# A change to a kernel

A Trainium2 kernel in raw Bass. Each change is traced through the code before it is run; then its result is given, and at the end why.

## The inputs

The reference program's inputs, by name, type and shape:

~~~text
x: float32 [8, 256, 1024]
itok_B_2_6: int32 [8]
itok_B_1_7: int32 [8]
L0_cond_W_gate: float32 [2752, 1024]
L0_cond_W_up: float32 [2752, 1024]
L0_cond_W_down: float32 [1024, 2752]
L0_cond_A_gate: float32 [1, 16, 16, 1024]
L0_cond_B_gate: float32 [1, 16, 2752, 16]
L0_cond_A_up: float32 [1, 16, 16, 1024]
L0_cond_B_up: float32 [1, 16, 2752, 16]
L0_cond_A_down: float32 [1, 16, 16, 2752]
L0_cond_B_down: float32 [1, 16, 1024, 16]
L1_cond_weight: float32 [1024, 1024]
L1_cond_bias: float32 [1024]
L1_cond_lora_a_weights: float32 [8, 16, 1024]
L1_cond_lora_b_weights: float32 [8, 1024, 16]
L1_cond_scaling_factors: float32 [8]
~~~

## The kernel

This version passes the check below. Parts that the changes do not touch are left out, as marked.

~~~python
from contextlib import ExitStack
import concourse.bass as bass
from concourse import mybir
F32 = mybir.dt.float32
F32R = mybir.dt.float32r
ACT = mybir.ActivationFunctionType
ALU = mybir.AluOpType
P = 128
Q = 32
NQ = P // Q
KT = 8
KP = KT // 2
# ... lines 13 to 17 left out
USES = {"P1": ["A11"], "P2": ["A12"], "P3": ["S4"], "P4": ["A22"], "P5": ["S1"], "P6": ["S2"], "P7": ["S3"],
        "N": ["N"], "C": ["S"], "D": [], "A0": [], "A1": [], "E11": [], "E21": [], "E12": [], "E22": [],
        "c1": ["A11"], "c": ["A12"], "d1": ["A21"], "d": ["A22"]}
MOVES = {"P1": "B11", "P2": "B21", "P3": "B22", "P4": "T4", "P5": "T1", "P6": "T2", "P7": "T3"}
PLAIN = 2
REGIONS = ["B11", "B21", "T2", "B22", "T1", "T3", "T4"]
def build(nc, x, l0_index, l1_index, w_gate, w_up, w_down, a_gate, b_gate, a_up, b_up, a_down, b_down,
# ... lines 25 to 40 left out
    with ExitStack() as ctx:
# ... lines 42 to 98 left out
        bias = at("bias", 209472, [P, KT])
        scale_row, pick, pick_half, pick_scale = (at(n, 209504 + 32 * j, [Q, NB]) for j, n in enumerate(
            ("scale_row", "pick", "pick_half", "pick_scale")))
        t_mask = at("t_mask", 209632, [P, 2])
        ps = [ctx.enter_context(nc.psum_tensor(f"ps{j}", [P, T], F32)) for j in range(4)]
        def bank(z, name):
            i = "abcd".index(name)
            return ps[2 * z + i // 2][:, (i % 2) * TT:(i % 2 + 1) * TT]
        def x_slot(kq, name):
            part = xt[kq][:, :, :].rearrange("p (j e) t -> p j e t", e=2)
            row, col = int(name[1]) - 1, int(name[2]) - 1
            return part[:, :, row, col * TT:(col + 1) * TT]
        def x_source(name, kq):
            if name == "T1":
                return xs[0][:, :, :]
            if name == "T2":
                return xs[1 - kq][:, :, :]
            if name == "T3":
                return x_slot(0, ("B12", "B22")[kq])
            if name == "T4":
                return x_slot(0, ("B21", "B11")[kq])
            return x_slot(kq, name)
        def x_home(name, kq, l):
            return XR[name][:, l, 2 * kq:2 * kq + 2, :]
        class Order:
            def __init__(self, name, names):
                self.sem = sem(name)
                self.names = list(names)
                self.value = {n: i + 1 for i, n in enumerate(self.names)}
                assert len(self.value) == len(self.names)
                self.so_far = 0
            def up(self, name):
                assert self.names[self.so_far] == name, (self.names[self.so_far], name)
                self.so_far += 1
                return self.sem
            def after(self, name):
                return self.value[name]
        def full(U):
            return U // UNITS * FULL + min(U % UNITS + 1, FULL) if U >= 0 else 0
        def half_tile(U):
            return U % UNITS == FULL
        def plain(U):
            return U % UNITS < PLAIN
        def seven(U):
            return U // UNITS * (FULL - PLAIN) + min(max(U % UNITS + 1 - PLAIN, 0), FULL - PLAIN) if U >= 0 else 0
        def seven_half(U):
            return U // UNITS * (UNITS - PLAIN) + max(U % UNITS + 1 - PLAIN, 0) if U >= 0 else 0
        def seven_before(U):
            V = U - 1
            while V >= 0 and (plain(V) or half_tile(V)):
                V -= 1
            return V
        def summed_before(U):
            V = U - 1
            while V >= 0 and plain(V):
                V -= 1
            return V
        def stages_of(u):
            if u == 0:
                return ["c1", "c", "d1", "d", "A0", "A1"]
# ... lines 159 to 165 stand in the diff
        def c11_stage(U):
            return (U, "E11" if plain(U) else "P2")
        def last_stage(U):
            return (U, "E22" if plain(U) else stages_of(U % UNITS)[-1])
        STAGES = []
        for U in range(ALL):
            for s in stages_of(U % UNITS):
                STAGES += [(U - 1, e) for e in ("E11", "E21", "E12", "E22")] if s == "first" else [(U, s)]
        pe_a = Order("pe_a", STAGES)
        ITEMS = [(U, item, s) for U, s in STAGES for item in USES[s]]
        w_at = {(U, item): n for n, (U, item, _) in enumerate(ITEMS)}
        w_hi, w_lo = sem("w_hi"), sem("w_lo")
        first_full = {"G": sem("first_gate"), "U": sem("first_up")}
        x_first_full = {n: sem(f"x_first_full{n}") for n in (2, 4, 6)}
        raw_full = [sem(f"raw_full{j}") for j in range(RAW)]
        tg_full, tu_full = sem("tg_full"), sem("tu_full")
        s_ready = [sem(f"s{j + 1}_ready") for j in range(4)]
        ag_turned, b_turned, bf_hi, bf_lo = (sem(n) for n in ("ag_turned", "b_turned", "bf_hi", "bf_lo"))
        ag_hi, ag_lo = sem("ag_hi"), sem("ag_lo")
        p1_done, silu1_done, silu2_done = (sem(n) for n in ("p1_done", "silu1_done", "silu2_done"))
        q_done, v_done, c22_done, c22d_done, c21_done, c12_done, act1_done, act2_done = (sem(n) for n in (
            "q_done", "v_done", "c22_done", "c22d_done", "c21_done", "c12_done", "act1_done", "act2_done"))
        act_stored = [sem(f"act_stored{c}") for c in range(2)]
        t_kept, t_hi, t_lo, mask_set = (sem(n) for n in ("t_kept", "t_hi", "t_lo", "mask_set"))
        indices_loaded, bias_loaded, scale_loaded, zeros_set, pick_set, pick_ready = (sem(n) for n in (
            "indices_loaded", "bias_loaded", "scale_loaded", "zeros_set", "pick_set", "pick_ready"))
        spilled = sem("spilled")
        SPILL_UNITS = [3, 4, 5, 6, 9, 10, 11, 12]
        def raw_order():
            order = [("x", 0, 0), ("x", 0, 1), ("Ag", 0, 0)]
            for U in range(ALL):
                h, u = divmod(U, UNITS)
                if u == 0:
                    if h == 1:
                        order += [("x", 1, 6), ("x", 1, 7)]
                    order += [("Ag", h, 1), ("G", U + 1), ("b", h, 0), ("U", U + 1)]
                    continue
                if u < FULL:
                    order.append(("G", U + 1))
                if u < FULL - 1:
                    order.append(("U", U + 1))
                if u < FULL and u % 2:
                    order.append(("b", h, (u + 1) // 2))
                if u in SPILL_UNITS:
                    order.append(("y", h, SPILL_UNITS.index(u)))
                if h == 0 and u in (18, 19):
                    order += [("x", 1, 2 * (u - 18) + j) for j in range(2)]
                if h == 0 and u == FULL - 1:
                    order += [("G", U + 2), ("x", 1, 4), ("x", 1, 5)]
                if h == 0 and u == FULL:
                    order += [("U", U + 1), ("Ag", 1, 0)]
                if h == 1 and u == FULL - 1:
                    order += [("D", 0, 0)]
                if h == 1 and u == FULL:
                    order += [("D", 0, 1)]
            for bb in range(BLOCKS):
                if bb < BLOCKS - 1:
                    order += [("D", bb + 1, 0), ("D", bb + 1, 1)]
                if bb == BLOCKS - 3:
# ... lines 225 to 242 left out
        for n, item in enumerate(RAW_ORDER):
# ... lines 244 to 282 left out
        T_ORDER = [i for i in RAW_ORDER if i[0] in ("D", "Bd", "Al", "Wo")]
# ... lines 284 to 342 left out
        def item_places(item, g):
            src = turned[t_at[item] % 2]
            ks = slice(4 * g, 4 * g + 4)
            if item[0] == "D":
# ... lines 347 to 378 left out
        def store_out(eng, m, c, qs=range(NQ)):
# ... lines 380 to 388 left out
        def _(eng):
# ... lines 390 to 397 left out
            def turn_tile(item):
# ... lines 399 to 404 left out
                if kind == "G":
                    if U > 0:
                        wait_w_low(eng, U - 1, "A12")
                        if seven_half(U - 1):
                            eng.wait_ge(s_ready[1], seven_half(U - 1))
# ... lines 410 to 412 left out
                else:
                    if U > 0:
                        wait_w_low(eng, U - 2 if half_tile(U - 1) else U - 1, "A22")
# ... lines 416 to 427 left out
                    name = {1: "S", 2: "N"}[i] if half_tile(V_) else f"S{i}"
                    wait_w_low(eng, V_, name)
            def sums(U, which):
                a11, a12 = parts(TG)
                a21, a22 = parts(TU)
                s1, s2, s3, s4 = (s[:, :, :] for s in s_sum)
                for i in which:
                    s_home_free(U, i)
                    if i == 1:
                        eng.wait_ge(tg_full, U + 1)
                        eng.wait_ge(tu_full, full(U))
                        if seven_half(U - 1):
                            eng.wait_ge(s_ready[1], seven_half(U - 1))
                        V.tensor_tensor(s1, a21, a22, ALU.add).then_inc(s_ready[0], 1)
                    elif i == 2:
                        if seven(U - 1):
                            eng.wait_ge(s_ready[3], seven(U - 1))
                        eng.wait_ge(s_ready[0], seven_half(U))
                        V.tensor_tensor(s2, s1, a11, ALU.subtract).then_inc(s_ready[1], 1)
                    elif i == 3:
                        V.tensor_tensor(s3, a11, a21, ALU.subtract).then_inc(s_ready[2], 1)
                    else:
                        eng.wait_ge(s_ready[1], seven_half(U))
                        V.tensor_tensor(s4, a12, s2, ALU.subtract).then_inc(s_ready[3], 1)
            def sums_half_tile(U):
# ... lines 453 to 455 left out
                eng.wait_ge(s_ready[1], seven_half(U - 1))
# ... lines 457 to 460 left out
            def turn_x(item):
# ... lines 462 to 474 left out
                elif h == 1 and n == 4:
                    wait_stage(eng, FULL - 1, "P4")
# ... lines 477 to 544 left out
            def add_q(U):
                eng.wait_ge(p1_done, seven_half(U))
                eng.wait_ge(act2_done, U)
                wait_stage(eng, U, "P6")
                V.tensor_tensor(qbuf[:, :], p1buf[:, :], bank(U % 2, "b"), ALU.add).then_inc(q_done, 1)
            def add_v(U):
                wait_stage(eng, U, "P7")
                eng.wait_ge(act_stored[1], 16 * U)
                V.tensor_tensor(vbuf[:, :], p1buf[:, :], bank(U % 2, "b"), ALU.add).then_inc(v_done, 1)
                eng.wait_ge(v_done, seven_half(U))
                V.tensor_tensor(vbuf[:, :], vbuf[:, :], bank(U % 2, "c"), ALU.add).then_inc(c22_done, 1)
            def add_v_third(U):
                wait_stage(eng, U, "P5")
                eng.wait_ge(act_stored[1], 16 * U)
                eng.wait_ge(q_done, seven_half(U))
                V.tensor_tensor(vbuf[:, :], qbuf[:, :], bank(U % 2, "c"), ALU.add).then_inc(v_done, 1)
            def add_c22_third(U):
                wait_stage(eng, U, "P7")
                eng.wait_ge(v_done, seven_half(U))
                V.tensor_tensor(vbuf[:, :], vbuf[:, :], bank(U % 2, "b"), ALU.add).then_inc(c22_done, 1)
            def add_c22(U):
                wait_stage(eng, U, "D")
                eng.wait_ge(c22_done, seven(U))
                V.tensor_tensor(vbuf[:, :], vbuf[:, :], bank(U % 2, "d"), ALU.add).then_inc(c22d_done, 1)
            def first_act(U):
                wait_stage(eng, U, "P4")
# ... lines 571 to 576 left out
            def add_c12(U):
                wait_stage(eng, U, "P3")
                eng.wait_ge(q_done, seven_half(U))
                V.tensor_tensor(qbuf[:, :], qbuf[:, :], bank(U % 2, "c"), ALU.add).then_inc(c12_done, 1)
            def second_act(U):
                rows = slice(0, HC if half_tile(U) else P)
                eng.wait_ge(silu2_done, U + 1)
                if half_tile(U):
                    eng.wait_ge(v_done, seven_half(U))
# ... lines 586 to 590 left out
                eng.wait_ge(silu1_done, U + 1)
                eng.wait_ge(act_stored[0], 16 * U)
                V.tensor_tensor(c21buf[:, :], s1buf[:, :], bank(U % 2, "b"), ALU.mult).then_inc(act1_done, 1)
            def plain_act2(U):
                wait_stage(eng, U, "E22")
                eng.wait_ge(silu2_done, U + 1)
                eng.wait_ge(act_stored[1], 16 * U)
                V.tensor_tensor(vbuf[:, :], qbuf[:, :], bank(U % 2, "d"), ALU.mult).then_inc(act2_done, 1)
            def half_tile_first(U):
                c11 = bank(U % 2, "a")
                eng.wait_ge(silu1_done, U + 1)
                eng.wait_ge(act_stored[0], 16 * U)
                V.tensor_tensor(c21buf[0:HC, :], s1buf[0:HC, :], c11[HC:P, :], ALU.mult).then_inc(act1_done, 1)
            def half_tile_second(U):
                c = bank(U % 2, "c")
                wait_stage(eng, U, "C")
                eng.wait_ge(p1_done, seven_half(U))
                eng.wait_ge(act2_done, U)
                V.tensor_tensor(qbuf[0:HC, :], p1buf[0:HC, :], c[0:HC, :], ALU.add).then_inc(q_done, 1)
                eng.wait_ge(act_stored[1], 16 * U)
                V.tensor_tensor(vbuf[0:HC, :], p1buf[HC:P, :], c[HC:P, :], ALU.add).then_inc(v_done, 1)
            def first_unit(U):
                h = U // UNITS
                if h == 0:
                    turn_x(("x", 0, 4))
                    turn_x(("x", 0, 5))
                    turn_ag(("Ag", 0, 0))
                else:
                    second_act(U - 1)
                x_low(h, "B11", 1)
                turn_x(("x", h, 6))
                turn_x(("x", h, 7))
                x_low(h, "B12", 1)
                turn_ag(("Ag", h, 1))
                turn_tile(("G", U + 1))
                x_sum(h, "T1", 0)
                x_sum(h, "T2", 0)
                turn_b(("b", h, 0))
                turn_tile(("U", U + 1))
                x_low(h, "T1", 0)
                x_sum(h, "T1", 1)
                b_low(U)
                x_low(h, "T2", 0)
                for p in range(2):
                    for w in range(2):
                        t_low(h, p, w)
                b_low(U + 1)
                x_low(h, "T1", 1)
                x_sum(h, "T2", 1)
            def second_unit(U):
                h = U // UNITS
                turn_tile(("G", U + 1))
                turn_tile(("U", U + 1))
                sums(U + 1, (1, 2))
                x_low(h, "T2", 1)
                plain_act1(U - 1)
                plain_act2(U - 1)
                x_sum(h, "T3", 0)
                x_sum(h, "T3", 1)
                turn_b(("b", h, 1))
# ... lines 651 to 657 stand in the diff
            def third_unit(U):
# ... lines 659 to 677 stand in the diff
                    second_act(U - 1)
                add_q(U)
                turn_tile(("G", U + 1))
                if u + 1 < FULL:
                    turn_tile(("U", U + 1))
                if u % 2:
                    turn_b(("b", h, (u + 1) // 2))
                if u + 1 < FULL:
# ... lines 686 to 694 stand in the diff
                b_low(U + 1)
                first_act(U)
                if h == 0 and u in (18, 19):
                    for j in range(2):
                        turn_x(("x", 1, 2 * (u - 18) + j))
                if h == 0 and u == FULL - 1:
                    turn_tile(("G", U + 2))
                if h == 1 and u == FULL - 1:
                    turn_item(("D", 0, 0))
                add_c12(U)
                if h == 0 and u == FULL - 1:
                    turn_x(("x", 1, 4))
                    turn_x(("x", 1, 5))
            def last_unit(U):
                h = U // UNITS
                second_act(U - 1)
                if h == 0:
                    turn_tile(("U", U + 1))
                    x_low(1, "B12", 0)
                    x_low(1, "B11", 0)
                    x_low(1, "B21", 0)
                    turn_ag(("Ag", 1, 0))
                    half_tile_first(U)
                else:
                    turn_item(("D", 0, 1))
                    half_tile_first(U)
                    turn_ad(0)
                half_tile_second(U)
            def turn_item(item):
                n = t_at[item]
                src = take(item)
                dst = turned[n % 2]
                if n == 0:
                    wait_w_low(eng, ALL - 2, "A22")
                    eng.wait_ge(s_ready[2], seven(ALL - 1))
                elif n == 1:
                    wait_w_low(eng, ALL - 1, "A12")
                    for i in range(2):
                        eng.wait_ge(s_ready[i], seven_half(ALL - 1))
                    eng.wait_ge(s_ready[3], seven(ALL - 1))
                else:
                    earlier = T_ORDER[n - 2]
                    if earlier[0] == "Bd":
                        eng.wait_ge(bd_lo, earlier[1] + 1)
                    else:
                        eng.wait_ge(it_lo.sem, it_lo.after(earlier))
                if item[0] == "D":
                    if item[1] < BLOCKS - 1:
                        V.transpose(dst[:, :].rearrange("p (c g i) -> p c g i", c=2, g=16),
                                    src[:, :].rearrange("p (g c i) -> p c g i", g=16, c=2)).then_inc(it_turned, 1)
                    else:
                        V.transpose(dst[:, :], src[:, :]).then_inc(it_turned, 1)
                elif item[0] == "Bd":
                    V.transpose(dst[0:Q, :].rearrange("p (i j) -> p j i", j=Q),
                                src[0:Q, :].rearrange("p (b j r) -> p j b r", b=2, r=R)).then_inc(it_turned, 1)
                elif item[0] == "Al":
                    V.transpose(dst[:, :].rearrange("p (k w i) -> p w k i", k=KT, w=4),
                                src[:, :].rearrange("p (w k i) -> p w k i", k=KT, w=4)).then_inc(it_turned, 1)
                else:
# ... lines 754 to 827 left out
            def down_block(bb):
                for n, s in enumerate(s for s in B_CLOSE if s[0] == bb):
                    add_down(s)
                    if n == 2:
                        turn_item(("D", bb + 1, 0))
                    elif n == 4:
                        turn_item(("D", bb + 1, 1))
# ... lines 835 to 963 left out
            turn_tile(("U", 0))
# ... lines 965 to 988 left out
        def _(sp):
# ... lines 990 to 1108 left out
            def load_acc(pr, k):
                wait_stage(sp, ALL - 1, ("P1" if k < 4 else "P2") if pr == 0 else "C")
                sp.dma_start(acc[pr][:, k, :], xt_d[k, :, pr * T:(pr + 1) * T]).then_inc(acc_loaded[pr][k], 16)
            for item in RAW_ORDER:
# ... lines 1113 to 1139 left out
                elif kind == "D":
                    load_down(item)
                    bb = item[1]
                    if item == ("D", 0, 0):
                        load_act(0)
                        load_act(1)
                    elif item == ("D", 1, 1):
# ... lines 1147 to 1169 left out
        def _(eng):
# ... lines 1171 to 1180 left out
            def w_high(U, item):
                n = w_at[U, item]
                assert n == made[0]
                made[0] += 1
                if n >= RING:
                    earlier, _, stage_ = ITEMS[n - RING]
                    wait_stage(eng, earlier, stage_)
                if item in ("A11", "A12"):
                    eng.wait_ge(tg_full, U + 1)
                elif item in ("A21", "A22"):
                    eng.wait_ge(tu_full, full(U))
                elif item in ("S", "S1", "N", "S2"):
                    eng.wait_ge(s_ready["SN".index(item) if len(item) == 1 else int(item[1]) - 1], seven_half(U))
                else:
                    eng.wait_ge(s_ready[int(item[1]) - 1], seven(U))
                src, hi, _ = w_places(U, item)
                A.activation(hi, src, ACT.Copy).then_inc(w_hi, 1)
            def ag_high(h, p):
                eng.wait_ge(ag_turned, 2 * h + p + 1)
                if h == 1:
                    for item in (("S3", "S4") if p == 0 else ("N", "S")):
# ... lines 1202 to 1205 left out
            X_FREE = {"B11": (FULL, "P1"), "B21": (FULL, "P2"), "T2": (FULL, "C"), "B22": (FULL, "C"),
                      "T1": (FULL - 1, "P5"), "B12": (FULL - 1, "P7"), "T4": (FULL - 1, "P4")}
# ... lines 1208 to 1221 left out
            def copy_p1(U):
                wait_stage(eng, U, "P1")
# ... lines 1224 to 1233 left out
            def silu_second(U):
                rows = slice(0, HC if half_tile(U) else P)
                if half_tile(U):
                    eng.wait_ge(q_done, seven_half(U))
# ... lines 1238 to 1261 left out
                    wait_stage(eng, *last_stage(U - 2))
                for w in range(2):
                    if u == FULL:
                        A.activation(Bf[u % 2][:, w, :, (1 - w) * HC:(2 - w) * HC], zeros[:, :, :], ACT.Copy)
                    for r in BF_HI[w]:
                        rows = slice(r * Q, (r + 1) * Q)
                        src, home, _ = b_places(u, w, slice(w * Q, (w + 1) * Q), rows, rows)
                        last = A.activation(home, src, ACT.Copy)
                last.then_inc(bf_hi, 1)
            def t_keep(h, p):
                wait_stage(eng, h * UNITS, f"A{p}")
                eng.wait_ge(mask_set, NQ)
                if h == 1:
                    eng.wait_ge(act2_done, UNITS)
                for b in range(2):
                    cols = slice(b * NS, (b + 1) * NS)
                    A.activation(tw[:, p, cols], bank(1, "dc"[p])[:, cols], ACT.Copy, scale=t_mask[:, b:b + 1]
                                 ).then_inc(t_kept, 1)
            def t_high(h, p):
                cols = slice(p * TT, (p + 1) * TT)
                eng.wait_ge(t_kept, 4 * h + 2 * p + 2)
                for w in range(2):
                    if h == 1:
                        wait_stage(eng, FULL, "C")
                    A.activation(Tm[w][TM_HI[w], cols], tw[TM_HI[w], p, :], ACT.Copy)
                    A.activation(Tm[w][TM_AGAIN[w], cols], tw[2 * w * Q:(2 * w + 1) * Q, p, :], ACT.Copy
                                 ).then_inc(t_hi, 1)
            def first_unit(U):
                h = U // UNITS
                if h == 1:
                    x_high(h, "B22", 0)
                    silu_second(U - 1)
                x_high(h, "B11", 1)
                ag_high(h, 0)
                x_high(h, "B21", 1)
                if h == 1:
                    store_act(U - 1)
                x_high(h, "B12", 1)
                x_high(h, "B22", 1)
                ag_high(h, 1)
                w_high(U + 1, "A11")
                w_high(U + 1, "A12")
                x_high(h, "T1", 0)
                x_high(h, "T2", 0)
                w_high(U + 1, "A21")
                w_high(U + 1, "A22")
                b_high(U)
                x_high(h, "T1", 1)
                for p in range(2):
                    t_keep(h, p)
                for p in range(2):
                    t_high(h, p)
                b_high(U + 1)
            def second_unit(U):
                h = U // UNITS
                silu_first(U - 1)
                silu_plain(U - 1)
                x_high(h, "T2", 1)
                w_high(U + 1, "A11")
                silu_first(U)
# ... lines 1322 to 1340 stand in the diff
                b_high(U + 1)
                w_high(U + 1, "S2")
                w_high(U + 1, "S1")
                w_high(U + 1, "S3")
            def unit(U):
                h, u = divmod(U, UNITS)
                if not plain(U - 1):
                    silu_second(U - 1)
                copy_p1(U)
                w_high(U, "A12")
                store_act(U - 1)
                w_high(U, "A22")
                w_high(U, "S4")
                if u == FULL - 1:
                    if h == 1:
                        act_high(0, 0)
                w_high(U + 1, "A11")
                b_high(U + 1)
                if u == FULL - 1:
                    if h == 0:
                        x_high(1, "B12", 0)
                    else:
                        act_high(1, 0)
                if u < FULL - 1:
                    w_high(U + 1, "S2")
                    silu_first(U)
                    w_high(U + 1, "S1")
                    w_high(U + 1, "S3")
                else:
                    silu_first(U)
                    w_high(U + 1, "N")
                    w_high(U + 1, "A12")
                    if h == 1:
                        item_high(("D", 0, 0))
                    w_high(U + 1, "S")
                if u in (SPILL_UNITS[3], SPILL_UNITS[7]):
                    spill(h, SPILL_UNITS.index(u) // 4)
            def last_unit(U):
                h = U // UNITS
                if h == 1:
                    silu_second(U - 1)
                copy_p1(U)
                if h == 0:
                    silu_second(U - 1)
                    w_high(U + 1, "A11")
                    x_high(1, "B11", 0)
                else:
                    item_high(("D", 0, 1))
                store_act(U - 1)
                silu_first(U)
                if h == 0:
                    w_high(U + 1, "A12")
                    x_high(1, "B21", 0)
                    w_high(U + 1, "A21")
                    w_high(U + 1, "A22")
                else:
                    ad_high(0)
                    act_high(0, 1)
            def act_high(t, pr):
                cols = slice(pr * T, (pr + 1) * T)
                eng.wait_ge(stage_loaded[t % 2], 16 * (t // 2 + 1))
                if t == 0:
                    wait_stage(eng, ALL - 2, "P5")
                elif t == 1:
                    wait_stage(eng, ALL - 2, "P7")
# ... lines 1406 to 1417 left out
            def item_high(item):
                eng.wait_ge(it_turned, t_at[item] + 1)
                if item[0] == "D":
                    bb = item[1]
                    if bb == 0:
                        wait_stage(eng, ALL - 2, "P4")
                    elif bb == 1:
                        wait_w_low(eng, ALL - 1, "S")
                        eng.wait_ge(v_done, seven_half(ALL - 1))
# ... lines 1427 to 1502 left out
            w_high(0, "A11")
            w_high(0, "A12")
            x_high(0, "B11", 0)
            x_high(0, "B21", 0)
            w_high(0, "A21")
            w_high(0, "A22")
# ... lines 1509 to 1529 left out
            for bb in range(BLOCKS - 1):
                act_high(2 * bb + 1, 1)
                act_high(2 * bb + 2, 0)
                item_high(("D", bb + 1, 0))
                item_high(("D", bb + 1, 1))
# ... lines 1535 to 1572 left out
                    item_high(("Wo", k + 2))
                if k % 2:
                    store_out(eng, m, 0)
                    if m < 2 * KT - 1:
                        store_out(eng, m, 1)
                    else:
                        store_out(eng, m, 1, range(2, NQ))
                if pr == 1 and k + 2 < KT:
                    bo_high(k + 2)
            for c in range(2):
                eng.wait_ge(out_stored[c], KT * NQ * 16)
        @block.gpsimd
        def _(eng):
            G = nc.gpsimd
            for q in range(NQ):
                eng.dma_start(bias[q * Q:(q + 1) * Q, :],
                              bias_in.rearrange("(q k i) -> q i k", q=NQ, k=KT)[q],
                              allow_slow_non_contiguous=True).then_inc(bias_loaded, 16)
            eng.memset(zeros[:, :, :], 0.0).then_inc(zeros_set, 1)
            eng.memset(pick[:, :], 1.0).then_inc(pick_set, 1)
            eng.wait_ge(pick_set, 1)
            parity = pick[:, :].rearrange("p (w b) -> p w b", b=2)
            eng.affine_select(out=parity[:, :, 0], in_=parity[:, :, 0], compare_op=ALU.is_ge, fill=0.0,
                              base=R - 1, pattern=[[0, 4]], channel_multiplier=-1).then_inc(pick_set, 1)
            eng.affine_select(out=parity[:, :, 1], in_=parity[:, :, 1], compare_op=ALU.is_ge, fill=0.0,
                              base=-R, pattern=[[0, 4]], channel_multiplier=1).then_inc(pick_set, 1)
            eng.wait_ge(pick_set, 3)
            G.tensor_scalar(pick_half[:, :], pick[:, :], 0.5, None, ALU.mult).then_inc(pick_ready, 1)
            made = [0]
            def w_low(U, item):
                n = w_at[U, item]
                assert n == made[0]
                made[0] += 1
                eng.wait_ge(w_hi, n + 1)
                src, hi, low = w_places(U, item)
                G.tensor_tensor(low, src, hi.bitcast(F32), ALU.subtract).then_inc(w_lo, 1)
            def x_low(h, name, kq):
                eng.wait_ge(x_hi.sem, x_hi.after((h, name, kq)))
                G.tensor_tensor(x_home(name, kq, 1), x_source(name, kq), x_home(name, kq, 0).bitcast(F32),
                                ALU.subtract).then_inc(x_lo_p.up((h, name, kq)), 1)
            def ag_low(h, p):
                eng.wait_ge(ag_hi, 2 * h + p + 1)
                G.tensor_tensor(AG[p][:, :, :, 1, :], ts[:, :].rearrange("p (k w r) -> p k w r", k=KT, w=2),
                                AG[p][:, :, :, 0, :].bitcast(F32), ALU.subtract).then_inc(ag_lo, 1)
            def first_unit(U):
                h = U // UNITS
                if h == 0:
                    for item in ("A11", "A12", "A21", "A22"):
                        w_low(U, item)
                else:
                    w_low(U, "A21")
                    w_low(U, "A22")
                x_low(h, "B22", 0)
                ag_low(h, 0)
                x_low(h, "B21", 1)
                x_low(h, "B22", 1)
                ag_low(h, 1)
                for item in ("A11", "A12", "A21", "A22"):
                    w_low(U + 1, item)
            def second_unit(U):
# ... lines 1633 to 1639 stand in the diff
            def act_low(t, pr):
                cols = slice(pr * T, (pr + 1) * T)
                eng.wait_ge(act_hi.sem, act_hi.after((t, pr)))
                G.tensor_tensor(acts[t % 3][:, 1, cols], stage[t % 2][:, cols],
                                acts[t % 3][:, 0, cols].bitcast(F32), ALU.subtract
                                ).then_inc(act_lo.up((t, pr)), 1)
            def item_low(item):
                for g in range(2):
                    eng.wait_ge(it_hi.sem, it_hi.after((item, g)))
                    src, hi, low = item_places(item, g)
                    last = G.tensor_tensor(low, src, hi.bitcast(F32), ALU.subtract)
                last.then_inc(it_lo.up(item), 1)
            def ad_low(bb):
                eng.wait_ge(ad_hi, bb + 1)
                G.tensor_tensor(Ad[bb % 2][:, :, :, 1, :], Ad_turned[:, :, :, :],
                                Ad[bb % 2][:, :, :, 0, :].bitcast(F32), ALU.subtract).then_inc(ad_lo, 1)
            def x1_low(pr, k):
                eng.wait_ge(x1_hi, pr * KT + k + 1)
                G.tensor_tensor(X1lo[pr][:, k, :], acc[pr][:, k, :],
                                X1hi[pr][k // 4][:, k % 4, :].bitcast(F32), ALU.subtract).then_inc(x1_lo_p, 1)
            for U in range(ALL):
                h, u = divmod(U, UNITS)
                if u == 0:
                    first_unit(U)
                elif u < PLAIN:
                    second_unit(U)
                elif u == PLAIN:
                    third_unit(U)
                elif u < FULL - 1:
                    for item in ("A12", "A22", "S4"):
                        w_low(U, item)
                    for item in ("A11", "S2", "S1", "S3"):
                        w_low(U + 1, item)
                elif u == FULL - 1:
                    for item in ("A12", "A22", "S4"):
                        w_low(U, item)
                    for item in ("A11", "N", "A12", "S"):
                        w_low(U + 1, item)
                elif h == 0:
                    w_low(U + 1, "A11")
                    w_low(U + 1, "A12")
            act_low(0, 0)
            act_low(1, 0)
            item_low(("D", 0, 0))
            item_low(("D", 0, 1))
            ad_low(0)
            act_low(0, 1)
            for bb in range(BLOCKS - 1):
                act_low(2 * bb + 1, 1)
                act_low(2 * bb + 2, 0)
                item_low(("D", bb + 1, 0))
                item_low(("D", bb + 1, 1))
                ad_low(bb + 1)
                act_low(2 * bb + 2, 1)
                if bb < BLOCKS - 2:
                    act_low(2 * bb + 3, 0)
            for k in range(KT):
                x1_low(0, k)
            item_low(("Wo", 0))
            item_low(("Wo", 1))
# ... lines 1700 to 1707 left out
        def _(eng):
# ... lines 1709 to 1724 left out
            def stage_p(U, name, dst, start=True):
                item = USES[name][0]
                wait_w_low(eng, U, item)
                if U % UNITS == PLAIN:
                    for kq in range(2):
                        wait_x_low(eng, U // UNITS, MOVES[name], kq)
                return product(U, item, MOVES[name], dst, start=start)
            def up(U, name, last):
                last.then_inc(pe_a.up((U, name)), 1)
# ... lines 1734 to 1741 left out
            def free_c(U):
                at_least(c12_done, seven(U - 2))
                at_least(v_done, seven_half(U - 2))
# ... lines 1745 to 1752 left out
            def a_product(U, p, kq):
                h = U // UNITS
                dst = bank(1, "dc"[p])
                if kq == 0:
                    at_least(c22d_done, seven(U - 1))
                    at_least(v_done, seven_half(U - 1))
# ... lines 1759 to 1793 left out
                        for j in range(2):
                            matmul(dst, ring[w_at[0, item] % RING][:, wl, j, :], XR[region][:, xl, j, :],
                                   start=(wl, xl, e, j) == (0, 0, 0, 0))
            def first_unit(U):
                a, b, c, d = (bank(U % 2, n) for n in "abcd")
                free_a(U)
                if U == 0:
                    very_first(a)
                else:
                    plain_part(U, "a", a, 1, 1, 0)
                free_b(U)
                plain_part(U, "b", b, 2, 1, 0)
                free_c(U)
                plain_part(U, "c", c, 1, 2, 0)
                free_d(U)
                plain_part(U, "d", d, 2, 2, 0)
                a_product(U, 0, 0)
                plain_part(U, "a", a, 1, 1, 1)
                plain_part(U, "b", b, 2, 1, 1)
                chunk2(U, "c", c, 1, range(2, KP), False)
                chunk2(U, "d", d, 2, range(2, KP), False)
                up(U, "A0", a_product(U, 0, 1))
                a_product(U, 1, 0)
                up(U, "A1", a_product(U, 1, 1))
            def first_adapters(U):
                a, b, c, d = (bank(U % 2, n) for n in "abcd")
                up(U, "E11", adapter(U, 0, 0, a))
                up(U, "E21", adapter(U, 1, 0, b))
                up(U, "E12", adapter(U, 0, 1, c))
                up(U, "E22", adapter(U, 1, 1, d))
            def chunk1(U, dst, row):
                for e in range(2):
                    item = f"A{row}{e + 1}"
                    wait_w_low(eng, U, item)
                    product(U, item, f"B{e + 1}1", dst, start=(e == 0), stop=False)
            def second_unit(U):
                a, b, c, d = (bank(U % 2, n) for n in "abcd")
                free_a(U)
                chunk1(U, a, 1)
                free_b(U)
                chunk1(U, b, 2)
                first_adapters(U - 1)
                up(U, "E11", adapter(U, 0, 0, a))
                up(U, "E21", adapter(U, 1, 0, b))
                free_c(U)
                chunk2(U, "c", c, 1, range(KP), True)
                up(U, "E12", adapter(U, 0, 1, c))
                free_d(U)
                chunk2(U, "d", d, 2, range(KP), True)
                up(U, "E22", adapter(U, 1, 1, d))
            def third_unit(U):
                a, b, c, d = (bank(U % 2, n) for n in "abcd")
                free_a(U)
                up(U, "P1", stage_p(U, "P1", a))
                free_b(U)
                up(U, "P6", stage_p(U, "P6", b))
                free_c(U)
                up(U, "P5", stage_p(U, "P5", c))
                eng.wait_ge(p1_done, seven_half(U))
                stage_p(U, "P2", a, start=False)
# ... lines 1854 to 1864 stand in the diff
            def unit(U):
                a, b, c, d = (bank(U % 2, n) for n in "abcd")
                free_a(U)
                up(U, "P1", stage_p(U, "P1", a))
                free_b(U)
                up(U, "P6", stage_p(U, "P6", b))
                free_c(U)
                up(U, "P5", stage_p(U, "P5", c))
                eng.wait_ge(q_done, seven_half(U))
                up(U, "P7", stage_p(U, "P7", b, start=False))
                eng.wait_ge(p1_done, seven_half(U))
                stage_p(U, "P2", a, start=False)
                up(U, "P2", adapter(U, 0, 0, a))
                free_d(U)
                up(U, "D", adapter(U, 1, 1, d, start=True))
                eng.wait_ge(v_done, seven_half(U))
                stage_p(U, "P4", b, start=False)
                up(U, "P4", adapter(U, 1, 0, b))
                eng.wait_ge(c22_done, seven(U))
                stage_p(U, "P3", c, start=False)
                up(U, "P3", adapter(U, 0, 1, c))
            def last_unit(U):
                a, b, c, d = (bank(U % 2, n) for n in "abcd")
                free_a(U)
                up(U, "P1", stage_p(U, "P1", a))
                free_c(U)
                wait_w_low(eng, U, "N")
                up(U, "N", product(U, "N", "T2", c))
                eng.wait_ge(p1_done, seven_half(U))
                stage_p(U, "P2", a, start=False)
                adapter(U, 0, 0, a)
                up(U, "P2", adapter(U, 1, 0, a))
                wait_w_low(eng, U, "S")
                product(U, "S", "B22", c, start=False)
                adapter(U, 0, 1, c)
                up(U, "C", adapter(U, 1, 1, c))
            def tok(p):
                return slice(p * TT, (p + 1) * TT)
            def open_pair(s):
                earlier = before_in_pair[s]
                if earlier is not None:
                    eng.wait_ge(b_added.sem, b_added.after(earlier))
                elif pair_of[s] < 2:
                    eng.wait_ge(silu1_done, ALL - 1)
                    eng.wait_ge(c21_done, seven(ALL - 1))
                    eng.wait_ge(c12_done, seven(ALL - 1))
                    eng.wait_ge(c22d_done, seven(ALL - 1))
                elif pair_of[s] == 2:
                    eng.wait_ge(act1_done, ALL)
                else:
                    eng.wait_ge(v_done, seven_half(ALL - 1))
                return ps[pair_of[s]]
            def tiles_there(bb, pr):
                for t in (2 * bb, 2 * bb + 1):
                    if t < FULL:
                        eng.wait_ge(act_lo.sem, act_lo.after((t, pr)))
                    else:
                        eng.wait_ge(last_lo, pr + 1)
            def down_tile(dst, s, c, stop):
                bb, k, pr = s
                act = acts[(2 * bb + c) % 3]
                for wl, xl in THREE:
                    if s == (0, 0, 0) and c == 0 and wl == 1:
                        for e in range(2):
                            eng.wait_ge(it_lo.sem, it_lo.after(("D", 0, e)))
# ... lines 1930 to 1963 left out
            def down_block(bb):
                for e in range(2):
                    if bb == 0:
                        eng.wait_ge(it_hi.sem, it_hi.after((("D", 0, e), 1)))
                    else:
                        eng.wait_ge(it_lo.sem, it_lo.after(("D", bb, e)))
# ... lines 1970 to 1981 left out
            def last_block(bb):
                for e in range(2):
                    eng.wait_ge(it_lo.sem, it_lo.after(("D", bb, e)))
# ... lines 1985 to 2099 left out
~~~

## The check

Each version is built for the chip and then run in the instruction-level simulator with its race detector on. The run must end, and the outputs must be finite and agree with the reference within bounds. A version can fail by a data race, a semaphore race, a deadlock, NaN or inf, wrong values, a read of memory that it has not written, or a refusal by the build. The simulator fills memory that was never written with NaN and refuses most reads of bytes that still belong to an earlier tile.

## Change 1, to the kernel above

~~~diff
--- before.py
+++ after.py
@@ -159,7 +159,7 @@
             if u < PLAIN:
                 return ["first", "E11", "E21", "c1", "c", "E12", "d1", "d", "E22"]
             if u == PLAIN:
-                return ["P1", "P6", "P5", "P2", "D", "P3", "P7", "P4"]
+                return ["P1", "P6", "P5", "P2", "D", "P7", "P3", "P4"]
             if u == FULL:
                 return ["P1", "N", "P2", "C"]
             return ["P1", "P6", "P5", "P7", "P2", "D", "P4", "P3"]
@@ -651,7 +651,7 @@
                 plain_act1(U)
                 x_sum(h, "T4", 0)
                 x_sum(h, "T4", 1)
-                sums(U + 1, (4,))
+                sums(U + 1, (3,))
                 plain_act2(U)
                 b_low(U + 1)
                 x_low(h, "T3", 0)
@@ -659,19 +659,19 @@
                 h = U // UNITS
                 add_q(U)
                 x_low(h, "T3", 1)
-                sums(U, (3,))
+                sums(U, (4,))
                 add_v_third(U)
                 x_low(h, "T4", 0)
                 x_low(h, "T4", 1)
+                add_c22_third(U)
+                add_c22(U)
                 turn_tile(("G", U + 1))
                 turn_tile(("U", U + 1))
                 sums(U + 1, (1, 2))
-                add_c22_third(U)
-                add_c22(U)
+                add_c12(U)
                 sums(U + 1, (3, 4))
                 b_low(U + 1)
                 first_act(U)
-                add_c12(U)
             def unit(U):
                 h, u = divmod(U, UNITS)
                 if not plain(U - 1):
@@ -686,9 +686,9 @@
                     sums(U + 1, (1, 2, 3))
                 else:
                     sums_half_tile(U + 1)
+                add_v(U)
                 if u in SPILL_UNITS:
                     turn_x(("y", h, SPILL_UNITS.index(u)))
-                add_v(U)
                 if u + 1 < FULL:
                     sums(U + 1, (4,))
                 add_c22(U)
@@ -1322,19 +1322,19 @@
                 store_act(U - 1)
                 w_high(U + 1, "S2")
                 silu_plain(U)
+                w_high(U + 1, "S1")
                 b_high(U + 1)
-                w_high(U + 1, "S1")
                 x_high(h, "T3", 0)
                 x_high(h, "T3", 1)
                 w_high(U + 1, "A12")
             def third_unit(U):
                 h = U // UNITS
                 copy_p1(U)
-                w_high(U, "S4")
+                w_high(U, "S3")
                 store_act(U - 1)
                 x_high(h, "T4", 0)
                 x_high(h, "T4", 1)
-                w_high(U, "S3")
+                w_high(U, "S4")
                 w_high(U, "A22")
                 silu_first(U)
                 w_high(U + 1, "A11")
@@ -1633,7 +1633,7 @@
                 for item in ("A11", "S2", "S1", "A12"):
                     w_low(U + 1, item)
             def third_unit(U):
-                for item in ("S4", "S3", "A22"):
+                for item in ("S3", "S4", "A22"):
                     w_low(U, item)
                 for item in ("A11", "S2", "S1", "S3"):
                     w_low(U + 1, item)
@@ -1854,11 +1854,11 @@
                 up(U, "P2", adapter(U, 0, 0, a))
                 free_d(U)
                 up(U, "D", adapter(U, 1, 1, d, start=True))
+                eng.wait_ge(q_done, seven_half(U))
+                up(U, "P7", stage_p(U, "P7", b))
                 eng.wait_ge(v_done, seven_half(U))
                 stage_p(U, "P3", c, start=False)
                 up(U, "P3", adapter(U, 0, 1, c))
-                eng.wait_ge(q_done, seven_half(U))
-                up(U, "P7", stage_p(U, "P7", b))
                 eng.wait_ge(c22_done, seven(U))
                 stage_p(U, "P4", b, start=False)
                 up(U, "P4", adapter(U, 1, 0, b))
~~~

### Trace

1. Hunks in order.
 - `stages_of` for u == 2: P7 now precedes P3. This alters `pe_a` values, and `ITEMS` swaps S3 and S4.
 - Vector `second_unit`: sum 3 replaces sum 4 for U+1 (`s_sum`, `s_ready[2]`).
 - Vector `third_unit`: sum 4 replaces sum 3. `add_c22_third` and `add_c22` move before the turns, and `add_c12` moves before sums (3, 4), hence before `first_act` (qbuf, vbuf, banks b, c, d).
 - Vector `unit`: `add_v` moves ahead of the y turn.
 - Scalar: S1 moves before `b_high`, and S3/S4 swap.
 - GpSimd: S3/S4 swap.
 - Tensor: P7 moves before the v_done wait and P3.

2. Do the orders agree? For U = 2, `STAGES` gives P1, P6, P5, P2, D, P7, P3, P4. The tensor queue calls `up` for P1, P6, P5, P2, D, P7, P3, P4, so the assert in `Order.up` holds. Items are A11, S2, S1, A12, S3, S4, A22. Scalar `second_unit(1)` makes A11, S2, S1, A12 and `third_unit(2)` makes S3, S4, A22; GpSimd does the same. `assert n == made[0]` holds in both halves.

3. Are S3 and S4 made in time? In `second_unit(1)`, sums 1 and 2 of U = 2 have already waited on `tg_full` and `tu_full`, so sum 3 reads filled a11 and a21. Sum 4 in `third_unit(2)` waits `s_ready[1] >= seven_half(2)` = 1, and a12 is still tile 2 because `turn_tile(("G", 3))` follows it. `w_high(2, "S4")` waits `s_ready[3] >= seven(2)` = 1. These close. Aliases of the S homes are in left-out lines.

4. Does the earlier `add_c22_third(2)` block the vector queue? It waits on P7, which needs S3 low, T3 low, P1/P6/P5/P2/D and q_done 1. Sum 3, both T3 lows and `add_q` are all earlier on the vector queue. `add_c12` waits P3, which needs S4 low (sum 4 is earlier), v_done 1 (`add_v_third` is earlier) and B22. Nothing needs tile 3. No cycle appears in the printed lines. The ring waits name items RING places back, and RING is left out.

5. Bank hazards. P7 restarts bank b after q_done, so `add_q` has read P6. P3 adds to bank c after v_done, so `add_v_third` has read P5. P4 adds to bank b after c22_done, so `add_c22_third` has read P7. The names a to d are distinct halves of `ps`. These are ordered.

6. Ordinary `unit`, U = 3: `add_v` waits P7, which needs q_done and S3 of U = 3, made in unit 2. The y turn feeds none of them in the printed lines. `add_v`'s `act_stored[1] >= 48` comes from `store_act(2)`, which also needs nothing from y. Take order is unchanged. It closes.

7. qbuf in `third_unit`, U = 2. `add_q` writes q = P1 + P6. `add_v_third` reads it into vbuf. `add_c12` then overwrites it in place: `V.tensor_tensor(qbuf[:, :], qbuf[:, :], bank(U % 2, "c"), ALU.add)`, giving q + P5 + P3. Does anything after that still need q? Before the change `first_act` ran ahead of `add_c12`; now it runs after.

8. What must `first_act(2)` read? In `unit`, P7 has `start=False`, so b = P6 + P7 + P4 and C21 lacks only P1. In `third_unit`, `stage_p(U, "P7", b)` starts afresh, so bank b finally holds P7 + P4 and the adapter, without P6. C21 = P1 + P6 + P7 + P4 then needs q. P6 survives only in qbuf, and in vbuf mixed with P5, P7 and D. p1buf holds P1 alone. Lines 571 to 576 are left out, but the passing arithmetic points to qbuf as the addend there.

9. Would that read be ordered after the new write? Between them on the vector queue stand sums 3 and 4 of U = 3 and `b_low(3)`. Sum 4 waits on `s_ready[1]`, incremented before `add_c12`. P4 depends on c22_done, not c12_done. No printed wait there carries c12_done. The Trainium skill's Vector engine page says program order does not make a same-engine read-after-write safe without a semaphore. The kernel guards such pairs even at distance: `add_c22_third` waits v_done after two `x_low` calls. The value would also be wrong, carrying P5 + P3 into C21.

10. Weighing: item order, bank order and progress hold. The fault is `add_c12` moved ahead of `first_act`, which still needs the old q. The detector would likely meet the unordered qbuf write and read at unit 2, before outputs are compared; if a hidden wait orders them, wrong values follow instead. The forecast is a data race on qbuf, with the left-out body of `first_act` as the remaining doubt.

Verdict before the run: it fails with a data race (chance of passing: 17 in 100).

### Result

The version failed with a data race.

~~~text
RaceCondition: Single-core race (core 0)
READ(qbuf_79) without proper synchronization with prior op WRITE(qbuf_79) which is DVE instruction #68, but this READ is only synchronized with DVE instructions through #67.
Prior Instruction I-318 : DVE TensorTensor wait:S[q_done]>=1 out=[dt.float32@qbuf_79_set:[[512, 128], [1, 512]]] in=[dt.float32@qbuf_79_set:[[512, 128], [1, 512]], dt.float32@ps1_set:[[1024, 128], [1, 512]]] op=AluOpType.add  update:S[c12_done]++1
Current Instruction I-329 : DVE TensorTensor wait:S[act_stored0]>=32 out=[dt.float32@c21buf_81_set:[[512, 128], [1, 512]]] in=[dt.float32@qbuf_79_set:[[512, 128], [1, 512]], dt.float32@ps0_set+512:[[1024, 128], [1, 512]]] op=AluOpType.add  update:S[c21_done]++1
~~~

## Trying a fix

Steps 7 to 9 found it: I-318 is `add_c12(2)`, DVE instruction #68, rewriting qbuf. I-329 is `first_act(2)`, with `act_stored0` >= 32 = 16 * 2, reading qbuf while synchronized only through #67. The moved `add_c12(U)` is the fault; the read needs the old q.

~~~diff
--- before.py
+++ after.py
@@ -669,8 +669,8 @@
                 turn_tile(("U", U + 1))
                 sums(U + 1, (1, 2))
-                add_c12(U)
                 sums(U + 1, (3, 4))
                 b_low(U + 1)
                 first_act(U)
+                add_c12(U)
             def unit(U):
                 h, u = divmod(U, UNITS)
~~~

`first_act(2)` again reads P1's partner sum q before `add_c12(2)` rewrites qbuf, as in `unit`. P4 waits on `c22_done`, not `c12_done`, so the order closes without a cycle. The early `add_c22_third`, P7 and sum 3 stay. The remaining risk is a hidden alias of the S3 home or a ring wait in left-out lines, above all in the second half, which the failed run did not reach. A pass is likely. Chance of passing: 85 in 100.

The patched version passed the check.

The run confirms that the fault at unit 2 is gone and that both halves finish with correct values; the patched version was not run on a chip. The patch cures the fault and gives up only the earlier place of `add_c12`. The other hunks passed together, none tested alone. "as in `unit`" holds for the order only: there P7 has `start=False`, so bank b already holds P6 and does not lack it.

## Why change 1 failed

The message supplies the rule: a read needs a synchronization that covers the latest writer of its bytes. Here a wait on `c12_done` would only quiet the race detector, since the read needs q = P1 + P6 and would get that sum with P5, P3 and the adapter's part added.

Before the change, `add_c12(U)` stood after `first_act(U)` on the vector queue, so q was read before it was overwritten.

A chip would be harmed (not run): the Trainium skill's Vector engine page says one intervening DVE op removes staleness, and several stand between, so the read would get the overwritten sum.

The trace in hindsight. The forecast was right, and by the true cause. Steps 7 to 9 decided it. Steps 8 and 9 rested on the left-out body of `first_act`. The message settles that doubt: the read takes qbuf and bank b, and the only wait it carries itself is on `act_stored0`. Step 3 left the S homes open and step 4 left RING open. The patched version keeps those reorderings and passes, so neither fails the check.

To carry over. When an in-place update is moved earlier on a queue, list every later reader of the old value in that buffer. Check both that it still gets the value it needs and that a wait covers the new writer.
